# A change to a kernel

A Trainium2 kernel in Tile. Each change is traced through the code before it is run; then its result is given, and at the end why.

## The inputs

The reference program's inputs, by name, type and shape:

~~~text
x: float32 [2708, 128]
adj: float32 [2708, 2708]
L0_gnn_W: float32 [128, 128]
L0_gnn_b: float32 [128]
L1_gnn_W: float32 [128, 128]
L1_gnn_a: float32 [1, 256]
L2_gnn_weight: float32 [128, 128]
L2_gnn_bias: float32 [128]
L3_gnn_node_weight: float32 [256, 128]
L3_gnn_node_bias: float32 [128]
L3_gnn_edge_weight: float32 [128, 128]
L3_gnn_edge_bias: float32 [128]
~~~

## The kernel

This version passes the check below. Parts that the changes do not touch are left out, as marked.

~~~python
import itertools
import math
from contextlib import ExitStack, contextmanager, nullcontext
import concourse.bass as bass
import concourse.tile as tile
from concourse import mybir
from concourse.masks import make_identity
from concourse._compat import with_exitstack
F32 = mybir.dt.float32
F16 = mybir.dt.float16
BF16 = mybir.dt.bfloat16
F32R = mybir.dt.float32r
I32 = mybir.dt.int32
AF = mybir.ActivationFunctionType
ALU = mybir.AluOpType
AX = mybir.AxisListType
N = 2708
F = 128
P = 128
NT = (N + P - 1) // P
NP = NT * P
BW = 512
NB = (N + BW - 1) // BW
KH = NT // 2
HALF = N // 2
SAMPLES = (1, 2, 3)
NS = len(SAMPLES) * P
CAP = 126
FIRST = NS // P
GM = 26
SENTINEL = 1.0e29
EMPTY = -1.0e5
RC_MAX = 10.0
MAXNORM = 1.0 - 0.004
MIN_NORM = 1e-15
MIN_NORM2 = 1e-30
LN_EPS = 1e-5
ATANH_MAX = 0.5 * math.log((1.0 + MAXNORM) / (1.0 - MAXNORM))
def rows(t):
    return min(P, N - t * P)
def width(b):
    return min(BW, N - b * BW)
def tiles(b):
    return range(b * (BW // P), min(NT, (b + 1) * (BW // P)))
@with_exitstack
# ... lines 46 to 62 left out
):
    nc = tc.nc
    const = ctx.enter_context(tc.tile_pool(name="const", bufs=1))
    col = ctx.enter_context(tc.tile_pool(name="col", bufs=1))
    psum = ctx.enter_context(tc.tile_pool(name="psum", bufs=1, space=bass.MemoryType.PSUM))
    ident = const.tile([P, P], F32, tag="ident", name="ident")
    make_identity(nc, ident)
    ones = const.tile([P, P], F32, tag="ones", name="ones")
    nc.gpsimd.memset(ones, 1.0)
    mean_w = const.tile([P, P], F32, tag="mean_w", name="mean_w")
    nc.gpsimd.memset(mean_w, 1.0 / F)
    centre_w = const.tile([P, P], F32, tag="centre_w", name="centre_w")
    nc.gpsimd.tensor_sub(centre_w, ident, mean_w)
    mean_to = const.tile([P, 4, 4], F32, tag="mean_to", name="mean_to")
# ... lines 77 to 79 left out
    eps_c = const.tile([P, 1], F32, tag="eps", name="eps_c")
    nc.gpsimd.memset(eps_c, LN_EPS)
    one_c = const.tile([P, 1], F32, tag="one", name="one_c")
    nc.gpsimd.memset(one_c, 1.0)
    ones_b = const.tile([P, P], BF16, tag="ones_b", name="ones_b")
    nc.gpsimd.memset(ones_b, 1.0)
    upper = const.tile([P, P], BF16, tag="upper", name="upper")
# ... lines 87 to 90 left out
    iota_i = const.tile([P, P], I32, tag="iota_i", name="iota_i")
    def iota(name, n, base, step, channel, dt=F32):
        nc.gpsimd.iota(iota_i[:, :n], pattern=[[step, n]], base=base, channel_multiplier=channel)
        t = const.tile([P, n], dt, tag=name, name=name)
        nc.gpsimd.tensor_copy(t, iota_i[:, :n])
        return t
# ... lines 97 to 102 left out
    valid = const.tile([P, NT], F32, tag="valid", name="valid")
    nc.gpsimd.tensor_scalar(valid, node_z, 0.0, None, op0=ALU.is_lt)
    pad_big = const.tile([P, NT], F32, tag="pad_big", name="pad_big")
    nc.gpsimd.tensor_scalar(pad_big, node_z, 0.0, None, op0=ALU.is_ge)
    nc.gpsimd.tensor_scalar(pad_big, pad_big, 1.0e30, None, op0=ALU.mult)
    neg_sum = const.tile([P, NB * NB], F32, tag="neg_sum", name="neg_sum")
    nc.gpsimd.memset(neg_sum, 0.0)
    row_sum = const.tile([P, NT], F32, tag="row_sum", name="row_sum")
    x = const.tile([P, NP], F32, tag="x", name="x")
    nc.gpsimd.memset(x[:, N:], 0.0)
    def load_const(src, shape, name):
        t = const.tile(shape, F32, tag=name, name=name)
        nc.scalar.dma_start(out=t, in_=src)
        return t
# ... lines 117 to 119 left out
    w1ext = const.tile([P, F + 2], F32, tag="w1ext", name="w1ext")
# ... lines 121 to 123 left out
    w2T_s, b2_s, b3n_s, b3e_s = (const.tile([P, F], F32, tag=n, name=n) for n in ("w2T_s", "b2_s", "b3n_s", "b3e_s"))
    w3_s = const.tile([P, 3 * F], F32, tag="w3_s", name="w3_s")
    def load_later():
        nc.scalar.dma_start(out=w2T_s, in_=w2T)
        nc.scalar.dma_start(out=b2_s, in_=b2.partition_broadcast(P))
        nc.scalar.dma_start(out=w3_s[:, :F], in_=w3e)
        nc.scalar.dma_start(out=w3_s[:, F : 2 * F], in_=w3n[:F, :])
        nc.scalar.dma_start(out=w3_s[:, 2 * F :], in_=w3n[F:, :])
        nc.scalar.dma_start(out=b3n_s, in_=b3n.partition_broadcast(P))
        nc.scalar.dma_start(out=b3e_s, in_=b3e.partition_broadcast(P))
    def centre(w, n, name):
        m = const.tile([P, n], F32, tag=name, name=name)
        nc.vector.tensor_reduce(m, w, AX.X, ALU.add)
        nc.vector.tensor_scalar(m, m, 1.0 / F, None, op0=ALU.mult)
        nc.vector.tensor_tensor(w, w, m.unsqueeze(2).to_broadcast([P, n, F]), op=ALU.subtract)
    centre(w0T_s.unsqueeze(1), 1, "w0_m")
    def acc_tile(b, name):
        return psum.tile([P, BW], F32, tag=f"acc{b}", name=name)
    def ps_tile(name):
        return psum.tile([P, BW], F32, tag="ps", name=name, bufs=2)
    pools = {}
    PE, ACT, DVE = mybir.EngineType.PE, mybir.EngineType.Activation, mybir.EngineType.DVE
    latest = {}
    @contextmanager
    def queued(*engines):
        traced = nc.cur_bb.bb.instructions
        n = len(traced)
        with ExitStack() as st:
            for e in engines:
                if e in latest:
                    st.enter_context(tc.issue_after(latest[e]))
            yield
        for i in traced[n:]:
            if i.engine in engines:
                latest[i.engine] = i
    def big_tile(tag, name, node_major=True, bufs=1):
        shape = [P, NT, F] if node_major else [P, NP]
        return pools["big"].tile(shape, F32, tag=tag, name=name, bufs=bufs)
    def bslice(b):
        return slice(b * BW, b * BW + width(b))
    def stream_pool():
        return tc.tile_pool(name="stream", bufs=3)
    def a_row(pool, k):
        t = pool.tile([P, N], F32, tag="as", name=f"as{k}")
        nc.sync.dma_start(out=t[: rows(k), :], in_=adjT[k * P : k * P + rows(k), :])
        return t
    def column_sums(dst, sq, b, w_col):
        for t in tiles(b):
            o = t * P - b * BW
            nc.tensor.matmul(dst[:, t : t + 1], lhsT=sq[:, o : o + P], rhs=w_col, start=True, stop=True)
    def square_block(src, b, name):
        sq = pools["blk"].tile([P, BW], F32, tag="sq", name=name)
        w = width(b)
        if w % P:
            nc.gpsimd.memset(sq[:, w : len(tiles(b)) * P], 0.0)
        nc.scalar.activation(sq[:, :w], src, AF.Square)
        return sq
    def bcast_block(src, b, name):
        ps = ps_tile(name)
        for t in tiles(b):
            o = t * P - b * BW
            nc.tensor.transpose(ps[:, o : o + P], src[:, t : t + 1].to_broadcast([P, P]), ident)
        return ps
    def spread(ps, src, b):
        for i, t in enumerate(tiles(b)):
            nc.tensor.transpose(ps[:, i * P : (i + 1) * P], src[:, i : i + 1].to_broadcast([P, P]), ident)
        return ps
    def norm_wide(pv, s, b, out, sq, r):
        w = width(b)
        nc.scalar.activation(sq[:, :w], s, AF.Square)
        nc.tensor.matmul(pv[:, :w], lhsT=mean_w, rhs=sq[:, :w], start=True, stop=True)
        nc.scalar.activation(r[:, :w], pv[:, :w], AF.Sqrt, bias=eps_c)
        nc.vector.reciprocal(r[:, :w], r[:, :w])
        nc.vector.tensor_mul(out, s, r[:, :w])
    def node_major_products(rhs, n, evict):
        per = BW // n
# ... lines 200 to 211 left out
    def layernorm(s, emit=None):
        st = acc_tile(0, "ln_st")
# ... lines 214 to 220 left out
        rstd = col.tile([P, NT], F32, tag="rstd", name="rstd")
# ... lines 222 to 230 left out
    def c_tile(name, n=NT):
        return col.tile([P, n], F32, tag=name, name=name)
    def clipped_norm(name, src, n=NT):
        t = c_tile(name, n)
        nc.vector.tensor_scalar(t, src, MIN_NORM2, None, op0=ALU.max)
        nc.scalar.activation(t, t, AF.Sqrt)
        return t
    def proj_scale(name, norm, n=NT):
        t = c_tile(name, n)
        nc.vector.tensor_scalar(t, norm, MAXNORM, None, op0=ALU.max)
        nc.vector.reciprocal(t, t)
        nc.vector.tensor_scalar(t, t, MAXNORM, None, op0=ALU.mult)
        return t
# ... lines 244 to 263 left out
    def divided(name, a, b, n=NT):
        t = c_tile(name, n)
        nc.vector.reciprocal(t, b)
        nc.vector.tensor_mul(t, a, t)
        return t
    def multiplied(name, a, b, n=NT):
        t = c_tile(name, n)
        nc.vector.tensor_mul(t, a, b)
        return t
    y = const.tile([P, F], F32, tag="y", name="y")
    y2 = c_tile("y2", 1)
    bsum = const.tile([P, F], F32, tag="bsum", name="bsum")
    w2ext = const.tile([P, F + 1], F32, tag="w2ext", name="w2ext")
    def prepare_rest():
        ysq = const.tile([P, F], F32, tag="ysq", name="ysq")
        nc.vector.tensor_mul(ysq, b2_s, b2_s)
        nc.vector.tensor_reduce(y2, ysq, AX.X, ALU.add)
        bn = clipped_norm("bn", y2, 1)
        bt = c_tile("bt", 1)
        nc.scalar.activation(bt, bn, AF.Tanh)
        bs = multiplied("bs", divided("bq", bt, bn, 1), proj_scale("bp", bt, 1), 1)
        nc.vector.tensor_scalar(y, b2_s, bs, None, op0=ALU.mult)
        nc.vector.tensor_mul(ysq, y, y)
        nc.vector.tensor_reduce(y2, ysq, AX.X, ALU.add)
        nc.vector.tensor_copy(w2ext[:, :F], w2T_s)
        nc.vector.tensor_mul(ysq, w2T_s, y)
        nc.vector.tensor_reduce(w2ext[:, F:], ysq, AX.X, ALU.add)
        nc.vector.tensor_add(bsum, b3n_s, b3e_s)
        centre(w3_s.rearrange("p (n f) -> p n f", f=F), 3, "w3_m")
        centre(bsum.unsqueeze(1), 1, "bs_m")
    def dense_attention(u_sb, xw_d, rc, w_row, w_col):
        with tc.tile_pool(name="l1", bufs=2) as lp, tc.tile_pool(name="slices", bufs=NT) as slp:
            xw = big_tile("z1", "xw_again")
            nc.sync.dma_start(out=xw, in_=xw_d.rearrange("(t p) f -> p t f", p=P))
            steps = [(b, j) for b in range(NB) for j in range(NT)]
            den, den_t, rb = {}, {}, {}
            slices, uacc = {}, {}
            def leaky_exp(t):
                nc.vector.scalar_tensor_tensor(t, t, 0.01, t, op0=ALU.mult, op1=ALU.max)
                nc.scalar.activation(t, t, AF.Exp)
            def prepare(i):
                b, j = steps[i]
                w, jw = width(b), rows(j)
                if j == 0:
                    pr = ps_tile(f"rb{b}")
# ... lines 309 to 311 left out
                    rb[b] = lp.tile([P, BW], F32, tag="rb", name=f"rb{b}")
# ... lines 313 to 317 left out
                d = lp.tile([P, NT, P], F32, tag="den", name=f"den{i}")
# ... lines 319 to 322 left out
                dt = lp.tile([P, BW], F32, tag="den_t", name=f"den_t{i}")
# ... lines 324 to 326 left out
            def numerator(i):
# ... lines 328 to 331 left out
                for k in range(NT):
                    kw = rows(k)
                    if j == 0:
                        slices[k] = slp.tile([P, BW], F32, tag="sl", name=f"sl{b}_{k}")
# ... lines 336 to 339 left out
                att = lp.tile([P, BW], F32, tag="att", name=f"att{i}")
                inv = lp.tile([P, BW], F32, tag="inv", name=f"inv{i}")
# ... lines 342 to 349 left out
            def aggregate(i, att):
# ... lines 351 to 357 left out
                if j == NT - 1:
                    ut = lp.tile([P, BW], F32, tag="ut", name=f"ut{b}", bufs=1)
# ... lines 360 to 375 left out
    def general_rest(u_sb):
        with stream_pool() as sp, tc.tile_pool(name="l3", bufs=1) as l3:
# ... lines 378 to 400 left out
            tmp = big_tile("z2", "l2_tmp")
            def evict_mx(t0, m, ps):
                nc.vector.tensor_copy(mx[:, t0 : t0 + m, :], ps)
                nc.scalar.activation(tmp[:, t0 : t0 + m, :], ps, AF.Square)
# ... lines 405 to 458 left out
            su = ps_tile("su")
# ... lines 460 to 489 left out
            nd = [l3.tile([P, NT, 3, F], BF16, tag=f"nd{n}", name=f"nd{n}") for n in range(n_mask)]
            def evict_p(t0, m, ps):
                nc.vector.tensor_copy(edge[:, t0 : t0 + m, :], ps[:, :, :F])
                for n in range(n_mask):
                    rest = pools["blk"].tile([P, F], F32, tag="rest", name=f"rest{t0}_{n}", bufs=3)
                    for u in range(m):
                        part = ps[:, u, (n + 1) * F : (n + 2) * F]
                        dst = nd[n][:, t0 + u]
                        nc.scalar.copy(dst[:, 0, :], part)
                        nc.vector.tensor_sub(rest, part, dst[:, 0, :])
                        nc.scalar.copy(dst[:, 1, :], rest)
                        nc.vector.tensor_sub(dst[:, 2, :], rest, dst[:, 1, :])
            node_major_products(w3_s, 3 * F, evict_p)
            acc = [acc_tile(b, f"a3_{b}") for b in range(NB)]
            for k in range(NT):
# ... lines 505 to 507 left out
                for n in range(n_mask):
                    m = l3.tile([P, N], BF16, tag=f"mask{n}", name=f"mask{n}_{k}", bufs=1)
# ... lines 510 to 512 left out
                dg = pools["blk"].tile([P, P], F32, tag="dg", name=f"dg{k}")
# ... lines 514 to 544 left out
    e1_l, e2_l, gj_l, occ_l = (col.tile([P, GM], F32, tag=n, name=n) for n in ("e1_l", "e2_l", "gj_l", "occ_l"))
    inval = col.tile([P, GM], F32, tag="inval", name="inval")
    row_i = col.tile([P, 2, GM], I32, tag="row_i", name="row_i")
    xw_i = col.tile([P, GM], I32, tag="xw_i", name="xw_i")
    flag_i = col.tile([1, 1], I32, tag="flag_i", name="flag_i")
    sc = col.tile([P, GM], F32, tag="sc", name="sc")
    bi = col.tile([P, GM], F32, tag="bi", name="bi")
    def group_matrix(dst, g):
        pg = ps_tile(f"gb{g}")
        nc.tensor.transpose(pg[:, :P], gj_l[:, g : g + 1].to_broadcast([P, P]), ident)
        nc.scalar.activation(dst[:, g, 2:], pg[:, 2:P], AF.Relu, scale=sc[:, g : g + 1], bias=bi[:, g : g + 1])
    rc = col.tile([P, NT, 2], F32, tag="rc", name="rc")
    rcl = col.tile([P, 2, NT], F32, tag="rcl", name="rcl")
    cmp_v = col.tile([P, 2, NT], F32, tag="cmp_v", name="cmp_v")
    samples = col.tile([P, NS], F32, tag="samples", name="samples")
    w_first = samples.rearrange("p (g j) -> p g j", j=P)
    counts = col.tile([P, 2, NS], BF16, tag="counts", name="counts")
    nc.gpsimd.memset(counts, 0.0)
    counted = col.tile([P, 2, NT + 1], F32, tag="counted", name="counted")
    nc.gpsimd.memset(counted[:, :, 0:1], 0.0)
    xw = const.tile([P, NT, F], F32, tag="xw", name="xw")
    xw_d = tc.dram_tile([NP, F], F32, name="xw_d")
    w_col = w1ext[:, F : F + 1]
    w_row = w1ext[:, F + 1 : F + 2]
    def prepare_finish():
        pw = ps_tile("pw")
        nc.tensor.matmul(pw[:, :2], lhsT=w1T_s, rhs=a1_s, start=True, stop=True)
        nc.vector.tensor_copy(w1ext[:, F : F + 2], pw[:, :2])
        centre(w1ext[:, :F].unsqueeze(1), 1, "w1_m")
        pb0 = ps_tile("pb0")
        nc.tensor.matmul(pb0[:, :1], lhsT=centre_w, rhs=b0_s, start=True, stop=True)
        nc.vector.tensor_copy(b0_s, pb0[:, :1])
    late = ctx.enter_context(tc.tile_pool(name="late", bufs=1))
    q_b = late.tile([P, NP], F32, tag="q_b", name="q_b")
    ut = late.tile([P, NP], F32, tag="ut", name="ut")
    ctx_keep = ctx.enter_context(ExitStack())
    keep = ctx_keep.enter_context(tc.tile_pool(name="keep", bufs=1))
# ... lines 582 to 592 left out
    def fetch_next():
        while True:
            if not waiting:
                waiting.extend(itertools.islice(fetches, 1))
            if not waiting:
                return
            d, c = waiting[0]
            if c == NB - 1:
                t = thin_place((0, 1, 2, 0)[d], f"B{d}_{c}")
            elif free_places:
                held.setdefault(d, []).append(free_places.pop(0))
                t = big_place(held[d][-1], f"B{d}_{c}")
            else:
                return
            waiting.pop()
            kept[d, c] = fill_tile(t, d, c)
# ... lines 609 to 639 left out
    def fill_tile(t, d, c):
        w = width(c)
        k0 = d * BW
        full = width(d) // P
        nc.sync.dma_start(
            out=t[:, :full, :w],
            in_=adjT[k0 : k0 + full * P, bslice(c)].rearrange("(t p) c -> p t c", p=P),
        )
        if full < len(tiles(d)):
            nc.gpsimd.memset(t[:, full, :w], 0.0)
            nc.sync.dma_start(out=t[: N - k0 - full * P, full, :w], in_=adjT[k0 + full * P :, bslice(c)])
        return t
    def big_place(i, name):
        if i == 11:
            return ut[:, : 4 * BW].rearrange("p (t c) -> p t c", c=BW)
        return keep.tile([P, 4, BW], F32, tag=f"place{i}", name=name)
    def thin_place(i, name, nt=4):
        return keep.tile([P, nt, width(NB - 1)], F32, tag=f"thin{i}", name=name)
    with tc.tile_pool(name="tri", bufs=1) as tp:
# ... lines 659 to 662 left out
        acc = [acc_tile(b, f"a0_{b}") for b in range(NB)]
        begun = set()
        def load_tile(d, c):
            name = f"A{d}_{c}"
            if c == NB - 1 and d not in (2, 3):
                t = thin_place(min(d, d % 2 + 2), name, len(tiles(d)))
            elif d < c:
                t = tp.tile([P, 4, BW], F32, tag="up", name=name, bufs=3)
            elif d < NB - 1:
                t = big_place(places[d, c], name)
            else:
                t = keep.tile([P, 2, BW], F32, tag="last", name=name, bufs=NB - 1)
            return fill_tile(t, d, c)
# ... lines 676 to 730 left out
        def row_products(c):
            for e in range(c + 1):
                multiply(c, e, kept[c, e])
        def centred(blocks):
            for b in blocks:
                w, cs = width(b), bslice(b)
                xc = ps_tile(f"xc{b}")
                nc.tensor.matmul(xc[:, :w], lhsT=centre_w, rhs=x[:, cs], start=True, stop=True)
                nc.scalar.copy(x[:, cs], xc[:, :w])
        works = {}
        def cuts(c):
            return [(i, i * P, min(P, width(c) - i * P)) for i in range(len(tiles(c)))]
        def node_span(c):
            return slice(tiles(c)[0], tiles(c)[-1] + 1)
        def last_products(c, part):
            with queued(PE):
                if part == 0 and c >= NB - 2:
                    unit(c)
                todo = [(d, k) for d in range(NB - 2, NB) if d >= c for k in tiles(d)]
                for d, k in todo[2 * part : 2 * part + 2]:
                    multiply(d, c, kept[d, c], [k])
        def degree_rows(c):
            w = width(c)
            works[c] = tp.tile([P, 4, BW], F32, tag="up", name=f"work{c}", bufs=3)
            with queued(PE):
                pd = spread(ps_tile(f"db{c}"), dcol[:, node_span(c)], c)
            with queued(ACT):
                nc.scalar.copy(works[c][:, 0, :w], pd[:, :w])
        def summed_up(c):
            w, cs = width(c), bslice(c)
            dw, s, sq = (works[c][:, i, :w] for i in range(3))
            with queued(DVE):
                nc.vector.tensor_mul(s, acc[c][:, :w], dw)
                nc.vector.scalar_tensor_tensor(s, s, b0_s, x[:, cs], op0=ALU.add, op1=ALU.add)
            with queued(ACT):
                nc.scalar.activation(sq, s, AF.Square)
        def norm_roots(c):
# ... lines 768 to 780 left out
            r = col.tile([4, P], F32, tag="norm_r", name=f"norm_r{c}", bufs=2)
# ... lines 782 to 848 left out
        def count(c, a=0, b=8):
            with queued(DVE):
                for t, i in itertools.islice(itertools.product(tiles(c), range(2)), a, b):
                    nc.vector.scalar_tensor_tensor(
                        counts[:, i, :],
                        samples,
                        cmp_v[:, i, t : t + 1],
                        counts[:, i, :],
                        op0=ALU.is_gt,
                        op1=ALU.add,
                        accum_out=counted[:, i, t + 1 : t + 2],
                    )
# ... lines 861 to 863 left out
        def check(d, c, t):
            nt, w = len(tiles(d)), width(c)
            with tc.issue_after(rooted[0]) if rooted else nullcontext():
                checks[d, c] = nc.scalar.activation(
                    below[:, :nt, :w],
                    t[:, :nt, :w],
                    AF.Relu,
                    scale=-1.0,
                    accum_out=neg_sum[:, NB * c + d : NB * c + d + 1],
                ).ins
        rooted = []
        for c in range(NB):
# ... lines 876 to 896 left out
            for d in range(NB - 2, NB):
                check(d, c, at[d])
            if c < 2:
                centred(range(3 * c, 3 * c + 3))
# ... lines 901 to 908 left out
        fetch_next()
# ... lines 910 to 946 left out
    with ctx_keep:
# ... lines 948 to 954 left out
        with tc.tile_pool(name="sort", bufs=1) as st_p:
            def srt(shape, name, dt=F32, bufs=1, tag=None):
                return st_p.tile(shape, dt, tag=tag or name, name=name, bufs=bufs)
# ... lines 958 to 1154 left out
    def grouped_attention(u_sb):
        adj_h = adjT.rearrange("k (h w) -> (k h) w", h=2)
        chunks = [(0, BW), (BW, 2 * BW), (2 * BW, HALF)]
        with tc.tile_pool(name="main", bufs=1) as mp:
            w_all = mp.tile([P, GM, P], F32, tag="w_all", name="w_all")
            xw_g = mp.tile([P, GM, F], F32, tag="xw_g", name="xw_g")
            nc.vector.tensor_copy(w_all[:, FIRST:, 0], sc[:, FIRST:])
            nc.vector.tensor_copy(w_all[:, FIRST:, 1], bi[:, FIRST:])
            def group_xw(g):
                nc.gpsimd.indirect_dma_start(
                    out=xw_g[:, g, :],
                    out_offset=None,
                    in_=xw_d,
                    in_offset=bass.IndirectOffsetOnAxis(ap=xw_i[:, g : g + 1], axis=0),
                )
            def node_major_u(t):
                pu = ps_tile(f"pu{t}")
                kw = rows(t)
                nc.tensor.transpose(pu[:, :P], ut[:, t * P : (t + 1) * P], ident)
                nc.vector.tensor_scalar(u_sb[:kw, t, :], pu[:kw, :P], e2[:kw, t : t + 1], None, op0=ALU.mult)
            nc.gpsimd.memset(ut[:, N:], 0.0)
            for h in range(2):
# ... lines 1177 to 1180 left out
                def gather(g):
                    gat[g] = mp.tile([P, HALF], F32, tag="gat", name=f"gat{h}_{g}", bufs=4)
                    return nc.gpsimd.indirect_dma_start(
                        out=gat[g],
                        out_offset=None,
                        in_=adj_h,
                        in_offset=bass.IndirectOffsetOnAxis(ap=row_i[:, h, g : g + 1], axis=0),
                    )
                def aggregate(g, att):
                    for c, (ca, cb) in enumerate(chunks):
                        nc.tensor.matmul(
                            uacc[c][:, : cb - ca],
                            lhsT=xw_g[:, g, :],
                            rhs=att[:, ca:cb],
                            start=(g == 0),
                            stop=(g == GM - 1),
                        )
# ... lines 1198 to 1204 left out
                for g in range(GM):
# ... lines 1206 to 1215 left out
                    ln_n = mp.tile([P, HALF], F32, tag="ln_n", name=f"ln{h}_{g}", bufs=2)
                    att = mp.tile([P, HALF], F32, tag="att", name=f"att{h}_{g}", bufs=3)
# ... lines 1218 to 1221 left out
                    for c, (ca, cb) in enumerate(chunks):
                        tag, nb = num_tags[(3 * g + c) % 5]
                        num = psum.tile([P, BW], F32, tag=tag, name=f"num{h}_{g}_{c}", bufs=nb)
# ... lines 1225 to 1246 left out
    def fast_rest(u_sb, pieces, scratch_pool, blk):
        rot = {"n": 0}
        def scratch(name):
            tag, nb = (("acc3", 1), ("ps", 2), ("acc4", 1), ("ps", 2), ("acc5", 1))[rot["n"] % 5]
            rot["n"] += 1
            return psum.tile([P, BW], F32, tag=tag, name=name, bufs=nb)
        def small(name, n):
            return scratch_pool.tile([P, n], F32, tag=name, name=name)
        def tile_span(b):
            return tiles(b)[0], tiles(b)[-1] + 1
        def product(weights, b, name):
            w = width(b)
            acc = psum.tile([P, BW], F32, tag=f"acc{b % 3}", name=name)
            for i in range(2):
                pc = pieces(b, i)
                for t in range(KH):
                    k = i * KH + t
                    kw = rows(k)
                    nc.tensor.matmul(
                        acc[:, :w],
                        lhsT=weights[:kw, k, :],
                        rhs=pc[:kw, t, :w],
                        start=(k == 0),
                        stop=(k == NT - 1),
                    )
            return acc
        def feature_sums(sq, b, name, w_col):
            st = scratch(name)
            column_sums_at(st, sq, b, w_col)
            return st
        def column_sums_at(st, sq, b, w_col, at=0):
            for i, t in enumerate(tiles(b)):
                nc.tensor.matmul(
                    st[:, at + i : at + i + 1], lhsT=sq[:, i * P : (i + 1) * P], rhs=w_col, start=True, stop=True
                )
        def atanh(name, z, n):
            lg = small(name + "l", n)
            nc.vector.tensor_scalar(lg, z, -1.0, 1.0, op0=ALU.mult, op1=ALU.add)
            nc.vector.reciprocal(lg, lg)
            nc.vector.scalar_tensor_tensor(lg, z, 1.0, lg, op0=ALU.add, op1=ALU.mult)
            nc.scalar.activation(lg, lg, AF.Ln)
            w = small(name + "w", n)
            nc.vector.tensor_mul(w, z, z)
            ser = small(name + "s", n)
            nc.vector.tensor_scalar(ser, w, 1.0 / 19.0, None, op0=ALU.mult)
            for d in (17, 15, 13, 11, 9, 7, 5, 3):
                nc.vector.scalar_tensor_tensor(ser, ser, 1.0 / d, w, op0=ALU.add, op1=ALU.mult)
            nc.vector.scalar_tensor_tensor(ser, ser, 1.0, z, op0=ALU.add, op1=ALU.mult)
            nc.vector.scalar_tensor_tensor(ser, z, 0.3, ser, op0=ALU.is_lt, op1=ALU.mult)
            nc.vector.tensor_scalar(w, z, 0.3, 0.5, op0=ALU.is_ge, op1=ALU.mult)
            nc.vector.tensor_mul(lg, lg, w)
            nc.vector.tensor_add(ser, ser, lg)
            return ser
        sums = scratch_pool.tile([P, 3, NT], F32, tag="sums", name="sums")
        var, mx2, mxy = sums[:, 0, :], sums[:, 1, :], sums[:, 2, :]
        rstd = scratch_pool.tile([P, NT], F32, tag="rstd", name="rstd1")
        mx = q_b.rearrange("p (t f) -> p t f", f=F)
        h = mx
        def after_attention(b, acc):
            w, cs = width(b), bslice(b)
            ta, tb = tile_span(b)
            n = tb - ta
            s = blk.tile([P, BW], F32, tag="s", name=f"s1_{b}")
            nc.vector.tensor_add(s[:, :w], acc[:, :w], x[:, cs])
            st = feature_sums(square_block(s[:, :w], b, f"asq{b}"), b, f"st1_{b}", mean_w[:, 0:1])
            nc.vector.tensor_copy(var[:, ta:tb], st[:, :n])
            nc.scalar.activation(rstd[:, ta:tb], st[:, :n], AF.Sqrt, bias=eps_c)
            nc.vector.reciprocal(rstd[:, ta:tb], rstd[:, ta:tb])
            pr = spread(scratch(f"pr{b}"), rstd[:, ta:tb], b)
            nc.vector.tensor_mul(x[:, cs], s[:, :w], pr[:, :w])
            for t0 in range(ta, tb, 2):
                pm = scratch(f"mx{t0}")
                for i in range(2):
                    nc.tensor.matmul(
                        pm[:, i * (F + 1) : (i + 1) * (F + 1)],
                        lhsT=x[:, (t0 + i) * P : (t0 + i + 1) * P],
                        rhs=w2ext,
                        start=True,
                        stop=True,
                    )
                pv = pm[:, : 2 * (F + 1)].rearrange("p (t f) -> p t f", f=F + 1)
                nc.scalar.copy(mx[:, t0 : t0 + 2, :], pv[:, :, :F])
                nc.vector.tensor_copy(mxy[:, t0 : t0 + 2], pv[:, :, F])
            for i, t in enumerate(tiles(b)):
                junk = blk.tile([P, F], F32, tag="junk", name=f"junk{t}")
                nc.scalar.activation(junk, mx[:, t, :], AF.Square, accum_out=mx2[:, t : t + 1])
        def hyperbolic(q, ta, tb):
            n = tb - ta
            def T(name):
                return small(f"{name}_{q}", n)
            def stt(o, i0, sc, i1, op0, op1):
                nc.vector.scalar_tensor_tensor(o, i0, sc, i1, op0=op0, op1=op1)
            v, m2, my, r = var[:, ta:tb], mx2[:, ta:tb], mxy[:, ta:tb], rstd[:, ta:tb]
            nr = scratch_pool.tile([P, 2, n], F32, tag=f"nr_{q}", name=f"nr_{q}")
# ... lines 1341 to 1346 left out
            inv = scratch_pool.tile([P, 2, n], F32, tag=f"inv_{q}", name=f"inv_{q}")
# ... lines 1348 to 1391 left out
            for i, t in enumerate(range(ta, tb)):
                yt = blk.tile([P, F], F32, tag="yt", name=f"yt{t}")
# ... lines 1394 to 1396 left out
        for b in range(NB):
            after_attention(b, product(u_sb, b, f"a1_{b}"))
            if b in spans:
                hyperbolic(b, *spans[b])
        edge = ut.rearrange("p (t f) -> p t f", f=F)
        node = scratch_pool.tile([P, NT, 2, F], F32R, tag="node", name="node")
        def after_hyperbolic(b, acc):
            w, cs = width(b), bslice(b)
            ta, tb = tile_span(b)
            n = tb - ta
            s = blk.tile([P, BW], F32, tag="s", name=f"s2_{b}")
            su = scratch(f"su{b}")
            column_sums_at(su, square_block(acc[:, :w], b, f"usq{b}"), b, ones[:, 0:1])
            nc.vector.tensor_scalar(s[:, :w], acc[:, :w], 0.0, None, op0=ALU.max)
            column_sums_at(su, square_block(s[:, :w], b, f"rsq{b}"), b, ones[:, 0:1], at=n)
            nr = small("unr", 8)
            inv = small("uinv", 8)
            nc.vector.tensor_scalar(nr[:, : 2 * n], su[:, : 2 * n], MIN_NORM2, None, op0=ALU.max)
            nc.scalar.activation(nr[:, : 2 * n], nr[:, : 2 * n], AF.Sqrt)
            nc.vector.reciprocal(inv[:, : 2 * n], nr[:, : 2 * n])
            g = small("g", 4)
            nc.vector.tensor_scalar(g[:, :n], inv[:, :n], ATANH_MAX, 1.0, op0=ALU.mult, op1=ALU.min)
            nc.vector.tensor_mul(g[:, :n], g[:, :n], nr[:, n : 2 * n])
            nc.scalar.activation(g[:, :n], g[:, :n], AF.Tanh)
            nc.vector.scalar_tensor_tensor(
                g[:, :n], g[:, :n], MAXNORM, inv[:, n : 2 * n], op0=ALU.min, op1=ALU.mult
            )
            pg = spread(scratch(f"pg{b}"), g, b)
            nc.vector.tensor_mul(s[:, :w], s[:, :w], pg[:, :w])
            nc.vector.tensor_add(s[:, :w], s[:, :w], x[:, cs])
            pm = scratch(f"mean{b}")
            nc.tensor.matmul(pm[:, :w], lhsT=mean_w, rhs=s[:, :w], start=True, stop=True)
            nc.vector.tensor_sub(s[:, :w], s[:, :w], pm[:, :w])
            norm_wide(scratch(f"var2_{b}"), s[:, :w], b, x[:, cs], blk.tile([P, BW], F32, tag="sq", name=f"wsq2_{b}"), blk.tile([P, BW], F32, tag="rs", name=f"rs2_{b}"))
            for t0 in range(ta, tb, 2):
                pp = scratch(f"pp{t0}")
                for i in range(2):
                    nc.tensor.matmul(
                        pp[:, i * 2 * F : (i + 1) * 2 * F],
                        lhsT=x[:, (t0 + i) * P : (t0 + i + 1) * P],
                        rhs=w3_s[:, : 2 * F],
                        start=True,
                        stop=True,
                    )
                pv = pp.rearrange("p (t n f) -> p t n f", t=2, f=F)
                nc.scalar.copy(edge[:, t0 : t0 + 2, :], pv[:, :, 0, :])
                dst = node[:, t0 : t0 + 2]
                nc.scalar.copy(dst[:, :, 0, :], pv[:, :, 1, :])
                nc.vector.tensor_sub(dst[:, :, 1, :], pv[:, :, 1, :], dst[:, :, 0, :].bitcast(F32))
        for b in range(NB):
            after_hyperbolic(b, product(h, b, f"a2_{b}"))
        for b in range(NB):
            w, cs = width(b), bslice(b)
            acc = psum.tile([P, BW], F32, tag=f"acc{b % 3}", name=f"a3_{b}")
            for i in range(2):
                pc = pieces(b, i)
                for ma, mb in ((0, 6), (6, KH)):
                    mask = scratch_pool.tile([P, 6, BW], F32R, tag="mask", name=f"mask{b}_{i}_{ma}", bufs=2)
                    last = i == 1 and mb == KH
                    mf = mb - 1 if last else mb
                    nc.vector.tensor_scalar(
                        mask[:, : mf - ma, :w], pc[:, ma:mf, :w], 0.0, None, op0=ALU.is_gt
                    )
                    if last:
                        kw = rows(NT - 1)
                        nc.vector.tensor_scalar(
                            mask[:kw, mf - ma, :w], pc[:kw, mf, :w], 0.0, None, op0=ALU.is_gt
                        )
                    for t in range(ma, mb):
                        k = i * KH + t
                        kw = rows(k)
                        nc.tensor.matmul(
                            acc[:, :w],
                            lhsT=edge[:kw, k, :],
                            rhs=pc[:kw, t, :w],
                            start=(k == 0),
                            stop=False,
                            skip_group_check=True,
                        )
                        for j in range(2):
                            nc.tensor.matmul(
                                acc[:, :w],
                                lhsT=node[:kw, k, j, :],
                                rhs=mask[:kw, t - ma, :w],
                                start=False,
                                stop=(k == NT - 1 and j == 1),
                                skip_group_check=True,
                            )
                        if k in tiles(b):
                            o = k * P - b * BW
                            dg = blk.tile([P, P], F32, tag="dg", name=f"dg{k}")
                            nc.vector.tensor_mul(dg[:kw, :kw], pc[:kw, t, o : o + kw], ident[:kw, :kw])
                            nc.tensor.matmul(
                                acc[:, o : o + kw],
                                lhsT=bsum[:kw, :],
                                rhs=dg[:kw, :kw],
                                start=False,
                                stop=False,
                                skip_group_check=True,
                            )
            s = blk.tile([P, BW], F32, tag="s", name=f"s3_{b}")
            nc.vector.scalar_tensor_tensor(s[:, :w], x[:, cs], 2.0, acc[:, :w], op0=ALU.mult, op1=ALU.add)
            ob = blk.tile([P, BW], F32, tag="ob", name=f"ob{b}")
            norm_wide(scratch(f"var3_{b}"), s[:, :w], b, ob[:, :w], blk.tile([P, BW], F32, tag="sq", name=f"wsq3_{b}"), blk.tile([P, BW], F32, tag="rs", name=f"rs3_{b}"))
            nc.sync.dma_start(out=outT[:, cs], in_=ob[:, :w])
    flag = nc.values_load(flag_i, min_val=0, max_val=1)
    with tc.If(flag > 0) as cmp:
        with tc.tile_pool(name="any", bufs=1) as any_p, tc.tile_pool(name="blk", bufs=2) as blk:
            pools["big"] = any_p
            pools["blk"] = blk
            u_sb = big_tile("z2", "u_any")
            dense_attention(u_sb, xw_d, rc, w_row, w_col)
            general_rest(u_sb)
    with cmp.Else():
        nc.scalar.preload_act_table_set("natural_log_exp_and_others")
        with tc.tile_pool(name="cb_a", bufs=2) as cb_a:
            u_sb = xw
            grouped_attention(u_sb)
            with (
                tc.tile_pool(name="cb_b", bufs=1) as cb_b,
                tc.tile_pool(name="rest", bufs=1) as rest_p,
                tc.tile_pool(name="blk2", bufs=2) as blk2,
            ):
                pools["blk"] = blk2
                count = {"n": 0}
                def pieces(b, i):
                    n = count["n"]
                    count["n"] += 1
                    pool = cb_b if n % 3 == 2 else cb_a
                    t = pool.tile([P, KH, BW], F32, tag="cb", name=f"cb{n}")
                    w, cs = width(b), bslice(b)
                    full = KH - i
                    k0 = i * KH * P
                    if n < 3:
                        with tc.issue_after(marks["begun"]):
                            nc.gpsimd.memset(t[:, :, 0:1], 0.0)
                    nc.sync.dma_start(
                        out=t[:, :full, :w],
                        in_=adjT[k0 : k0 + full * P, cs].rearrange("(t p) c -> p t c", p=P),
                    )
                    if i:
                        nc.sync.dma_start(out=t[: rows(NT - 1), full, :w], in_=adjT[k0 + full * P :, cs])
                    return t
                fast_rest(u_sb, pieces, rest_p, blk2)
def kernel(**inputs):
    import numpy as _np
    import concourse.bacc as _bacc
    import concourse.tile as _tile
    from concourse import mybir as _mybir
    from concourse.bass_utils import run_bass_kernel_spmd as _run
    a = {name: _np.asarray(v) for name, v in inputs.items()}
    laid = {
        "xT": a["x"].T,
        "adjT": a["adj"].T,
        "w0T": a["L0_gnn_W"].T,
        "b0": a["L0_gnn_b"].reshape(F, 1),
        "w1": a["L1_gnn_W"],
        "w1T": a["L1_gnn_W"].T,
        "a1": a["L1_gnn_a"].reshape(2, F).T,
        "w2T": a["L2_gnn_weight"].T,
        "b2": a["L2_gnn_bias"],
        "w3n": a["L3_gnn_node_weight"],
        "b3n": a["L3_gnn_node_bias"],
        "w3e": a["L3_gnn_edge_weight"],
        "b3e": a["L3_gnn_edge_bias"],
    }
    nc = _bacc.Bacc("TRN2", target_bir_lowering=False, num_devices=1)
    arrays, args = {}, []
    for name, v in laid.items():
        v = _np.ascontiguousarray(v)
        arrays[f"in_{name}_dram"] = v
        args.append(nc.dram_tensor(f"in_{name}_dram", v.shape, _mybir.dt.from_np(v.dtype), kind="ExternalInput").ap())
    args.append(nc.dram_tensor("out_0_dram", (F, N), _mybir.dt.float32, kind="ExternalOutput").ap())
    with _tile.TileContext(nc) as tc:
        kernel_body(tc, *args)
    r = _run(nc, [arrays], core_ids=[0])
    return _np.ascontiguousarray(r.results[0]["out_0_dram"].T)
~~~

## The check

Each version is built for the chip and then run in the instruction-level simulator with its race detector on. The run must end, and the outputs must be finite and agree with the reference within bounds. A version can fail by a data race, a semaphore race, a deadlock, NaN or inf, wrong values, a read of memory that it has not written, or a refusal by the build. The simulator fills memory that was never written with NaN and refuses most reads of bytes that still belong to an earlier tile. Tile gives a tile its slot at its first write; tiles of one tag take their slots in the order in which the code first writes them, while other ready work may be reordered; a deadlock over slots is found when the kernel is built.

## Change 1, to the kernel above

~~~diff
--- before.py
+++ after.py
@@ -105,6 +105,14 @@
     pad_big = const.tile([P, NT], F32, tag="pad_big", name="pad_big")
     nc.gpsimd.tensor_scalar(pad_big, node_z, 0.0, None, op0=ALU.is_ge)
     nc.gpsimd.tensor_scalar(pad_big, pad_big, 1.0e30, None, op0=ALU.mult)
+    sel = const.tile([P, P], F32R, tag="sel", name="sel")
+    sel_f = const.tile([P, P], F32, tag="sel_f", name="sel_f")
+    nc.gpsimd.memset(sel_f, 0.0)
+    for i in range(4):
+        nc.gpsimd.memset(sel_f[32 * i : 32 * i + 2, :], 1.0)
+    nc.gpsimd.tensor_copy(sel, sel_f)
+    odd = const.tile([P, 1], F32, tag="odd", name="odd")
+    sign = const.tile([P, 1], F32, tag="sign", name="sign")
     neg_sum = const.tile([P, NB * NB], F32, tag="neg_sum", name="neg_sum")
     nc.gpsimd.memset(neg_sum, 0.0)
     row_sum = const.tile([P, NT], F32, tag="row_sum", name="row_sum")
@@ -289,6 +297,8 @@
         nc.vector.tensor_mul(ysq, w2T_s, y)
         nc.vector.tensor_reduce(w2ext[:, F:], ysq, AX.X, ALU.add)
         nc.vector.tensor_add(bsum, b3n_s, b3e_s)
+        nc.vector.tensor_reduce(odd, ident.rearrange("p (a b) -> p b a", b=2)[:, 1, :], AX.X, ALU.add)
+        nc.vector.tensor_scalar(sign, odd, -2.0, 1.0, op0=ALU.mult, op1=ALU.add)
         centre(w3_s.rearrange("p (n f) -> p n f", f=F), 3, "w3_m")
         centre(bsum.unsqueeze(1), 1, "bs_m")
     def dense_attention(u_sb, xw_d, rc, w_row, w_col):
@@ -564,6 +574,7 @@
     nc.gpsimd.memset(counted[:, :, 0:1], 0.0)
     xw = const.tile([P, NT, F], F32, tag="xw", name="xw")
     xw_d = tc.dram_tile([NP, F], F32, name="xw_d")
+    diag_d = tc.dram_tile([N, 1], F32, name="diag_d")
     w_col = w1ext[:, F : F + 1]
     w_row = w1ext[:, F + 1 : F + 2]
     def prepare_finish():
@@ -906,6 +917,7 @@
                 prepare_finish()
         with tc.issue_after(scaled), tc.issue_after(rooted[0]):
             prepare_rest()
+        nc.sync.dma_start(out=diag_d, in_=bass.AP(tensor=adjT.tensor, offset=0, ap=[[N + 1, N], [1, 1]]))
         fetch_next()
         degree_rows(0)
         degree_rows(1)
@@ -1279,6 +1291,43 @@
                 nc.tensor.matmul(
                     st[:, at + i : at + i + 1], lhsT=sq[:, i * P : (i + 1) * P], rhs=w_col, start=True, stop=True
                 )
+        def group_sums(st, at, sq, b, w_cols):
+            for i in range(len(tiles(b))):
+                nc.tensor.matmul(
+                    st[32 * i : 32 * i + 32, at : at + P],
+                    lhsT=w_cols[:, :32],
+                    rhs=sq[:, i * P : (i + 1) * P],
+                    start=True,
+                    stop=True,
+                )
+        def group_spread(name, r, b):
+            n = len(tiles(b))
+            two = blk.tile([P, P], F32R, tag="two", name=f"two_{name}", bufs=3)
+            nc.scalar.activation(two[: 32 * n, :], r, AF.Copy, scale=sign[: 32 * n, :])
+            nc.vector.scalar_tensor_tensor(
+                two[: 32 * n, :], r, odd[: 32 * n, :], two[: 32 * n, :].bitcast(F32), op0=ALU.mult, op1=ALU.add
+            )
+            ps = scratch(name)
+            for i in range(n):
+                nc.tensor.matmul(
+                    ps[:, i * P : (i + 1) * P],
+                    lhsT=sel[32 * i : 32 * i + 32, :],
+                    rhs=two[32 * i : 32 * i + 32, :],
+                    start=True,
+                    stop=True,
+                )
+            return ps
+        def group_roots(name, st, b):
+            n = 32 * len(tiles(b))
+            r = blk.tile([P, P], F32, tag="gr", name=name)
+            nc.scalar.activation(r[:n, :], st[:n, :P], AF.Sqrt, bias=eps_c[:n, :])
+            nc.vector.reciprocal(r[:n, :], r[:n, :])
+            return r[:n, :]
+        def norm_groups(q, s, b, out):
+            st = scratch(f"st_{q}{b}")
+            group_sums(st, 0, square_block(s, b, f"sq_{q}{b}"), b, mean_w)
+            pr = group_spread(f"pr_{q}{b}", group_roots(f"gr_{q}{b}", st, b), b)
+            nc.vector.tensor_mul(out, s, pr[:, : width(b)])
         def atanh(name, z, n):
             lg = small(name + "l", n)
             nc.vector.tensor_scalar(lg, z, -1.0, 1.0, op0=ALU.mult, op1=ALU.add)
@@ -1308,11 +1357,22 @@
             n = tb - ta
             s = blk.tile([P, BW], F32, tag="s", name=f"s1_{b}")
             nc.vector.tensor_add(s[:, :w], acc[:, :w], x[:, cs])
-            st = feature_sums(square_block(s[:, :w], b, f"asq{b}"), b, f"st1_{b}", mean_w[:, 0:1])
+            asq = square_block(s[:, :w], b, f"asq{b}")
+            if b == NB - 1:
+                st = feature_sums(asq, b, f"st1_{b}", mean_w[:, 0:1])
+            else:
+                sg = scratch(f"sg{b}")
+                group_sums(sg, 0, asq, b, mean_w)
+                v4 = blk.tile([P, P], F32, tag="v4", name=f"v4_{b}")
+                nc.vector.tensor_copy(v4, sg[:, :P])
+                pr = group_spread(f"pr{b}", group_roots(f"gr{b}", sg, b), b)
+                st = scratch(f"st1_{b}")
+                nc.tensor.matmul(st[:, :4], lhsT=v4, rhs=ident[:, ::32], start=True, stop=True)
             nc.vector.tensor_copy(var[:, ta:tb], st[:, :n])
             nc.scalar.activation(rstd[:, ta:tb], st[:, :n], AF.Sqrt, bias=eps_c)
             nc.vector.reciprocal(rstd[:, ta:tb], rstd[:, ta:tb])
-            pr = spread(scratch(f"pr{b}"), rstd[:, ta:tb], b)
+            if b == NB - 1:
+                pr = spread(scratch(f"pr{b}"), rstd[:, ta:tb], b)
             nc.vector.tensor_mul(x[:, cs], s[:, :w], pr[:, :w])
             for t0 in range(ta, tb, 2):
                 pm = scratch(f"mx{t0}")
@@ -1405,29 +1465,29 @@
             ta, tb = tile_span(b)
             n = tb - ta
             s = blk.tile([P, BW], F32, tag="s", name=f"s2_{b}")
+            if w % P:
+                nc.gpsimd.memset(s[:, w : n * P], 0.0)
             su = scratch(f"su{b}")
-            column_sums_at(su, square_block(acc[:, :w], b, f"usq{b}"), b, ones[:, 0:1])
+            group_sums(su, 0, square_block(acc[:, :w], b, f"usq{b}"), b, ones)
             nc.vector.tensor_scalar(s[:, :w], acc[:, :w], 0.0, None, op0=ALU.max)
-            column_sums_at(su, square_block(s[:, :w], b, f"rsq{b}"), b, ones[:, 0:1], at=n)
-            nr = small("unr", 8)
-            inv = small("uinv", 8)
-            nc.vector.tensor_scalar(nr[:, : 2 * n], su[:, : 2 * n], MIN_NORM2, None, op0=ALU.max)
-            nc.scalar.activation(nr[:, : 2 * n], nr[:, : 2 * n], AF.Sqrt)
-            nc.vector.reciprocal(inv[:, : 2 * n], nr[:, : 2 * n])
-            g = small("g", 4)
-            nc.vector.tensor_scalar(g[:, :n], inv[:, :n], ATANH_MAX, 1.0, op0=ALU.mult, op1=ALU.min)
-            nc.vector.tensor_mul(g[:, :n], g[:, :n], nr[:, n : 2 * n])
-            nc.scalar.activation(g[:, :n], g[:, :n], AF.Tanh)
-            nc.vector.scalar_tensor_tensor(
-                g[:, :n], g[:, :n], MAXNORM, inv[:, n : 2 * n], op0=ALU.min, op1=ALU.mult
-            )
-            pg = spread(scratch(f"pg{b}"), g, b)
+            group_sums(su, 2 * P, s, b, mean_w)
+            group_sums(su, P, square_block(s[:, :w], b, f"rsq{b}"), b, ones)
+            pm = group_spread(f"mean{b}", su[: 32 * n, 2 * P : 3 * P], b)
+            nr = blk.tile([P, 2 * P], F32, tag="unr", name=f"unr{b}", bufs=1)[: 32 * n]
+            inv = blk.tile([P, 2 * P], F32, tag="uinv", name=f"uinv{b}", bufs=1)[: 32 * n]
+            g = blk.tile([P, P], F32, tag="ug", name=f"ug{b}", bufs=1)[: 32 * n]
+            nc.vector.tensor_scalar(nr, su[: 32 * n, : 2 * P], MIN_NORM2, None, op0=ALU.max)
+            nc.scalar.activation(nr, nr, AF.Sqrt)
+            nc.vector.reciprocal(inv, nr)
+            nc.vector.tensor_scalar(g, inv[:, :P], ATANH_MAX, 1.0, op0=ALU.mult, op1=ALU.min)
+            nc.vector.tensor_mul(g, g, nr[:, P:])
+            nc.scalar.activation(g, g, AF.Tanh)
+            nc.vector.scalar_tensor_tensor(g, g, MAXNORM, inv[:, P:], op0=ALU.min, op1=ALU.mult)
+            nc.vector.tensor_sub(s[:, :w], s[:, :w], pm[:, :w])
+            pg = group_spread(f"pg{b}", g, b)
             nc.vector.tensor_mul(s[:, :w], s[:, :w], pg[:, :w])
             nc.vector.tensor_add(s[:, :w], s[:, :w], x[:, cs])
-            pm = scratch(f"mean{b}")
-            nc.tensor.matmul(pm[:, :w], lhsT=mean_w, rhs=s[:, :w], start=True, stop=True)
-            nc.vector.tensor_sub(s[:, :w], s[:, :w], pm[:, :w])
-            norm_wide(scratch(f"var2_{b}"), s[:, :w], b, x[:, cs], blk.tile([P, BW], F32, tag="sq", name=f"wsq2_{b}"), blk.tile([P, BW], F32, tag="rs", name=f"rs2_{b}"))
+            norm_groups("l2_", s[:, :w], b, x[:, cs])
             for t0 in range(ta, tb, 2):
                 pp = scratch(f"pp{t0}")
                 for i in range(2):
@@ -1445,11 +1505,13 @@
                 nc.vector.tensor_sub(dst[:, :, 1, :], pv[:, :, 1, :], dst[:, :, 0, :].bitcast(F32))
         for b in range(NB):
             after_hyperbolic(b, product(h, b, f"a2_{b}"))
+        kw = rows(NT - 1)
+        nc.gpsimd.dma_start(out=edge[kw : kw + 1, NT - 1, :], in_=bsum[0:1, :])
         for b in range(NB):
             w, cs = width(b), bslice(b)
             acc = psum.tile([P, BW], F32, tag=f"acc{b % 3}", name=f"a3_{b}")
             for i in range(2):
-                pc = pieces(b, i)
+                pc = pieces(b, i, i == 1)
                 for ma, mb in ((0, 6), (6, KH)):
                     mask = scratch_pool.tile([P, 6, BW], F32R, tag="mask", name=f"mask{b}_{i}_{ma}", bufs=2)
                     last = i == 1 and mb == KH
@@ -1465,10 +1527,11 @@
                     for t in range(ma, mb):
                         k = i * KH + t
                         kw = rows(k)
+                        ke = kw + (k == NT - 1)
                         nc.tensor.matmul(
                             acc[:, :w],
-                            lhsT=edge[:kw, k, :],
-                            rhs=pc[:kw, t, :w],
+                            lhsT=edge[:ke, k, :],
+                            rhs=pc[:ke, t, :w],
                             start=(k == 0),
                             stop=False,
                             skip_group_check=True,
@@ -1482,22 +1545,13 @@
                                 stop=(k == NT - 1 and j == 1),
                                 skip_group_check=True,
                             )
-                        if k in tiles(b):
-                            o = k * P - b * BW
-                            dg = blk.tile([P, P], F32, tag="dg", name=f"dg{k}")
-                            nc.vector.tensor_mul(dg[:kw, :kw], pc[:kw, t, o : o + kw], ident[:kw, :kw])
-                            nc.tensor.matmul(
-                                acc[:, o : o + kw],
-                                lhsT=bsum[:kw, :],
-                                rhs=dg[:kw, :kw],
-                                start=False,
-                                stop=False,
-                                skip_group_check=True,
-                            )
             s = blk.tile([P, BW], F32, tag="s", name=f"s3_{b}")
             nc.vector.scalar_tensor_tensor(s[:, :w], x[:, cs], 2.0, acc[:, :w], op0=ALU.mult, op1=ALU.add)
             ob = blk.tile([P, BW], F32, tag="ob", name=f"ob{b}")
-            norm_wide(scratch(f"var3_{b}"), s[:, :w], b, ob[:, :w], blk.tile([P, BW], F32, tag="sq", name=f"wsq3_{b}"), blk.tile([P, BW], F32, tag="rs", name=f"rs3_{b}"))
+            if b == NB - 1:
+                norm_wide(scratch(f"var3_{b}"), s[:, :w], b, ob[:, :w], blk.tile([P, BW], F32, tag="sq", name=f"wsq3_{b}"), blk.tile([P, BW], F32, tag="rs", name=f"rs3_{b}"))
+            else:
+                norm_groups("l3_", s[:, :w], b, ob[:, :w])
             nc.sync.dma_start(out=outT[:, cs], in_=ob[:, :w])
     flag = nc.values_load(flag_i, min_val=0, max_val=1)
     with tc.If(flag > 0) as cmp:
@@ -1519,7 +1573,7 @@
             ):
                 pools["blk"] = blk2
                 count = {"n": 0}
-                def pieces(b, i):
+                def pieces(b, i, diagonal=False):
                     n = count["n"]
                     count["n"] += 1
                     pool = cb_b if n % 3 == 2 else cb_a
@@ -1535,7 +1589,12 @@
                         in_=adjT[k0 : k0 + full * P, cs].rearrange("(t p) c -> p t c", p=P),
                     )
                     if i:
-                        nc.sync.dma_start(out=t[: rows(NT - 1), full, :w], in_=adjT[k0 + full * P :, cs])
+                        kw = rows(NT - 1)
+                        nc.sync.dma_start(out=t[:kw, full, :w], in_=adjT[k0 + full * P :, cs])
+                        if diagonal:
+                            nc.sync.dma_start(
+                                out=t[kw : kw + 1, full, :w], in_=diag_d[cs, :].rearrange("c o -> o c")
+                            )
                     return t
                 fast_rest(u_sb, pieces, rest_p, blk2)
 def kernel(**inputs):
~~~

### Trace

1. Inventory, in diff order.
- Constants: `sel` (F32R), `sel_f`, `odd`, `sign`, filled on GpSimd and in `prepare_rest`.
- `diag_d` [2708, 1] in DRAM, filled by a strided sync DMA of `adjT`.
- `group_sums`: matmuls with M=32 into PSUM partitions 32i.
- `group_spread`: tag `two` (3 slots), matmuls with K=32, one scratch bank.
- `group_roots` uses tag `gr`; `norm_groups` joins the helpers.
- `after_attention`: `sg`, `v4`, `pr`, `st`.
- `after_hyperbolic`: one `su` bank with three column ranges; tags `unr`, `uinv`, `ug`.
- Third layer: bias row in `edge`, diagonal row in `pc`, `dg` removed, `norm_groups` for b<5.

2. Constants. `sel_f` is zeroed, then rows 0,1, 32,33, 64,65 and 96,97 become 1, and `tensor_copy(sel, sel_f)` writes F32R. `odd` sums columns 1,3,..,127 of `ident`: 1 on odd partitions and 0 on even ones. `sign` is then -1 or +1. All are written before `fast_rest` in code, and Tile orders the reads.

3. Does the hi/lo split give r back? At an even row `two` = round(r), then `r*0 + two` = hi. At an odd row `two` = -hi, then `r*1 - hi` = the remainder. `sel` adds rows 32i and 32i+1, so every output partition gets hi + lo. The other 30 rows have weight 0 and finite values. The arithmetic holds. The DVE operation has at most one PSUM tensor, `r`; `two` is in SBUF.

4. `group_sums`. For b=0, i=0..3: the output is `st[0:32]`, `[32:64]`, `[64:96]`, `[96:128]`, columns `at : at+128`, K=128, M=32. Could one `start=True` spoil another range? In `su` the ranges are 0, 256 and 128; each matmul is a complete group, and `first_mm` clears bits and not data, so finished columns keep their values. The four matmuls use four column tiles with all rows, and different column tiles may share a bank. No conflict here.

5. Last block, b=5: width 148, tiles 20 and 21, n=2. `square_block` fills columns 148:256. `s` gets its own memset `s[:, w : n * P]` before `group_sums(su, 2 * P, s, ...)`, so that read covers 256 written columns. `su[:64, :256]` is written in full, and so is `su[:64, 256:384]`. No unwritten read.

6. `after_attention`, b<5. `v4` row 32j holds the variance of tile j. `ident[:, ::32]` selects rows 0, 32, 64, 96, so `st[m, j] = v4[32j, m]`, the old layout, with n=4. At b=5 the old path remains.

7. Mean moved ahead of the scale. Formerly relu*g + x was centred. Now it is (relu - mean(relu))*g + x. g is one value per node, so it commutes; equality needs x with zero mean. The old first layer already formed variance as the mean of squares with no subtraction, which assumes centred s, and x = s*rstd. The values agree up to rounding.

8. Diagonal. The step is 2709 and the last index 2707*2709 = 7333263 = 2708²-1, in bounds. 2708 runs split over k=4 engines give 677 each, far below 65,535. `diag_d[cs, :]` goes to partition kw=20, slot 10 of the i=1 piece; the other load fills partitions 0..19. `ke` = 21 at k=21 only. `edge` row 20 of tile 21 gets `bsum` after the copies of t0=20 in code, and Tile orders that overwrite. The added term is bsum[f]*adj[c,c], what `dg` gave. The mask still reads 20 rows.

9. Scratch rotation: acc3, ps, acc4, ps, acc5. Can `pm` hold a slot that a tile needed before its release asks for? `su` and `pm` are followed by `pg`, and `pm` is last read by the `tensor_sub` before `pg` is made. In `after_attention`, `sg`, `pr`, `st` are three consecutive places of the rotation, on distinct slots. `two` is consumed by its own four matmuls. No cycle.

10. Space. `sel` and `sel_f` add 1 KiB to const. The blk pool gains `two` 1.5, `gr` 1, `v4` 1, `unr` 1, `uinv` 1 and `ug` 0.5 KiB, and loses `dg` 1 KiB. The earlier phase's total cannot be formed, since part of its tiles are in lines left out.

11. `group_spread` matmuls, for b=0:
`lhsT=sel[32 * i : 32 * i + 32, :]`, `rhs=two[32 * i : 32 * i + 32, :]`, output `ps[:, i * P : (i + 1) * P]`.
i=0: PE rows 0-31, all 128 output partitions, columns 0:128. i=1: rows 32-63, columns 128:256. i=2: rows 64-95, columns 256:384. i=3: rows 96-127, columns 384:512. All four land in one 2 KiB bank and in all four quadrants.
Is something between them? They are consecutive in the loop, each waits only for `two` and `sel`, already satisfied by i=0, and all are on TensorE, so they get queue order only. The Trainium skill's PSUM page states that matmuls of different row tiles may not access one bank at the same time, that software must synchronise them, and that disjoint columns of the same bank and quadrant still collide; above a few columns the chip raises the collision error.

12. Does in-order completion close this? The tensor engine page says matmuls start and end in program order, but also that different row groups run concurrently, starts about 4 ns apart, so writes of 128 columns overlap. Tile's bank tracking serialises pairs of two engines, not two TensorE instructions. Do the removed forms show the same pattern? `spread` used transposes with K=128, and the old mean and `norm_wide` used `mean_w` over all 128 rows: a single row tile. The exposure is new. At b=5 it remains, with i=0 and 1.

13. Weighing. Values, indices, the diagonal row, padding and rotation trace clean. The remaining finding is step 11: four row tiles write one PSUM bank with nothing ordering their overlap, first met at `pr0` in `after_attention(0)` and repeated at each `group_spread`. Whether the detector models row-tile concurrency is the main uncertainty; the unseen space total is the second. The forecast is a PSUM bank conflict, reported as a data race.

Verdict before the run: it fails with a data race (chance of passing: 42 in 100).

### Result

The version failed with a data race.

~~~text
PsumBankConflict: PSUM bank conflict (core 0): PE WRITE(pr0_14285) and the earlier PE WRITE(pr0_14285) both use PSUM bank 1, partitions 0-31, and nothing orders them: the earlier instruction is PE instruction #1168 and engine PE is only synchronized with PE instructions through #1163. PSUM collision: two Tensor Engine matmuls from different row tiles (stationary operands at SBUF partitions 0 and 32, tiling mode 32x128) write the same PSUM bank quadrant (partitions 0-127 and 0-127) without ordering. The PE array runs different row tiles of one tiling mode concurrently; on trn2 this is NRT error 1004 (PSUM_COLLISION) at 4 or more fp32 columns per matmul and silently wrong sums at 1-2 columns.
Prior Instruction I-14286 :  PE Matmult wait:S[DVE_49]>=1251 out=[dt.float32@pr0_14285_set:[[512, 128], [1, 128]]] in=[dt.float32r@two_pr0_14282_set:[[128, 32], [1, 128]], dt.float32r@sel_112_set:[[128, 32], [1, 128]]] start_tensor_calc=True stop_tensor_calc=True tile_size=(32, 128) tile_position=(0, 0) 
Current Instruction I-14287 :  PE Matmult out=[dt.float32@pr0_14285_set+128:[[512, 128], [1, 128]]] in=[dt.float32r@two_pr0_14282_set+4096:[[128, 32], [1, 128]], dt.float32r@sel_112_set+4096:[[128, 32], [1, 128]]] start_tensor_calc=True stop_tensor_calc=True tile_size=(32, 128) tile_position=(32, 0) 
~~~

## Trying a fix

Step 11 found this fault: I-14286 and I-14287 are its i=0 and i=1 matmuls, at tile positions (0, 0) and (32, 0), both writing PSUM bank 1 of `pr0_14285`. A repair must keep every matmul of one bank on one row tile, b=5 included.

~~~diff
--- before.py
+++ after.py
@@ -106,10 +106,4 @@
     nc.gpsimd.tensor_scalar(pad_big, node_z, 0.0, None, op0=ALU.is_ge)
     nc.gpsimd.tensor_scalar(pad_big, pad_big, 1.0e30, None, op0=ALU.mult)
-    sel = const.tile([P, P], F32R, tag="sel", name="sel")
-    sel_f = const.tile([P, P], F32, tag="sel_f", name="sel_f")
-    nc.gpsimd.memset(sel_f, 0.0)
-    for i in range(4):
-        nc.gpsimd.memset(sel_f[32 * i : 32 * i + 2, :], 1.0)
-    nc.gpsimd.tensor_copy(sel, sel_f)
     odd = const.tile([P, 1], F32, tag="odd", name="odd")
     sign = const.tile([P, 1], F32, tag="sign", name="sign")
@@ -1301,4 +1295,8 @@
                     stop=True,
                 )
+        sel = scratch_pool.tile([P, 4, P], F32R, tag="sel", name="sel")
+        for i in range(4):
+            nc.vector.tensor_scalar(sel[:, i, :], ones, 0.0, None, op0=ALU.mult)
+            nc.vector.tensor_copy(sel[32 * i : 32 * i + 2, i, :], ones[32 * i : 32 * i + 2, :])
         def group_spread(name, r, b):
             n = len(tiles(b))
@@ -1312,6 +1310,6 @@
                 nc.tensor.matmul(
                     ps[:, i * P : (i + 1) * P],
-                    lhsT=sel[32 * i : 32 * i + 32, :],
-                    rhs=two[32 * i : 32 * i + 32, :],
+                    lhsT=sel[: 32 * n, i, :],
+                    rhs=two[: 32 * n, :],
                     start=True,
                     stop=True,
@@ -1364,5 +1362,5 @@
                 sg = scratch(f"sg{b}")
                 group_sums(sg, 0, asq, b, mean_w)
-                v4 = blk.tile([P, P], F32, tag="v4", name=f"v4_{b}")
+                v4 = blk.tile([P, P], F32, tag="ug", name=f"v4_{b}", bufs=1)
                 nc.vector.tensor_copy(v4, sg[:, :P])
                 pr = group_spread(f"pr{b}", group_roots(f"gr{b}", sg, b), b)
~~~

Each spread matmul now starts at partition 0 and takes all 32n rows; selector i passes only rows 32i and 32i+1, so hi plus lo is unchanged and the other written, finite rows add zero. `sel` grows to 2 KiB in the last phase, offset by 1 KiB less const and `v4` sharing the `ug` slot. The bank fault should be gone; what remains is a numeric or race fault that it hid in the later layers. Chance of passing: 77 in 100.

The patched version passed the check.

The run confirms that the bank conflict is gone and the outputs agree; the patched version was not run on a chip. It cures the fault, giving up the overlap of row groups and the two slots of the tag `v4`, whose tile now uses the single `ug` slot. "A repair must keep every matmul of one bank on one row tile" is too strong: the message asks for ordering, and separate banks would also do. The 2 KiB sizing was not tested alone.

## Why change 1 failed

The deciding rule is in the message and in the Trainium skill's PSUM page: different row tiles may not access one bank at the same time, and software must order them. Before the change, `spread` contracted over all 128 partitions, so its transposes were one row tile and queue order sufficed. A chip would be harmed too: the page gives error 1004 as measured at 4 or more fp32 columns, and each matmul here writes 128.

The trace in hindsight. The forecast was right, and by the real cause. Step 11 decided it, and step 12 closed the escape through in-order completion.

The result settles the doubt in step 13 about the detector: it does report two row tiles in one bank. It also settles the space total that step 10 left open, since the failing version was built and ran to `pr0`. The moved mean of step 7, the diagonal row of step 8 and the rotation of step 9 stand unchanged in the patched version, so the check accepts them. The trace named no second fault, and none showed once the first was mended.

To carry over. When a change splits a matmul into contractions over partition slices that start at 32i, check whether their outputs share a PSUM bank and quadrant. Disjoint columns and TensorE queue order do not protect writes from different row tiles of one tiling mode in one bank and quadrant, while a split over output partitions with all rows (as in `group_sums`) uses column tiles and is allowed.
